# A change to a kernel

A Trainium2 kernel in Tile for eight cores. Each change is traced through the code before it is run; then its result is given, and at the end why.

## The inputs

From the reference program:

~~~python
kernel_name = 'mk_adaln_d1_jaxref_r8_82b8c5'
~~~

The reference program's inputs, by name, type and shape, before any split over the cores:

~~~text
L0_attn_x: bfloat16 [8, 512, 128]
L0_attn_W_qkv: bfloat16 [128, 3072]
L0_attn_W_out: bfloat16 [1024, 128]
L0_ffn_gate_w: bfloat16 [8, 128]
L0_ffn_expert_bias: bfloat16 [8]
L0_ffn_w_up: bfloat16 [8, 512, 128]
L0_ffn_w_down: bfloat16 [8, 128, 512]
L0_c: bfloat16 [8, 128]
L0_wmod: bfloat16 [128, 768]
~~~

## The kernel

This version passes the check below.

~~~python
import numpy as np
import ml_dtypes
import concourse.tile as tile
import concourse.bass as bass
from concourse import mybir
BF = mybir.dt.bfloat16
F32 = mybir.dt.float32
ACT = mybir.ActivationFunctionType
ALU = mybir.AluOpType
AX = mybir.AxisListType
NH = 16
NE = 8
def input_shard_spec():
    b = ("core_a", "core_b", "hbm")
    return {"L0_attn_x": (b, None, None), "L0_c": (b, None)}
def _rope_tables():
    p = np.arange(128)
    freq = 1.0 / 10000.0 ** (2.0 * ((p % 64) // 2) / 64.0)
    ang = np.arange(512)[None, :] * freq[:, None]
    cos = np.cos(ang)
    sin = np.sin(ang) * np.where(p % 2 == 0, -1.0, 1.0)[:, None]
    t = np.stack([cos, sin], axis=1).reshape(128, 2, 2, 256).transpose(0, 2, 1, 3)
    return np.ascontiguousarray(t).reshape(128, 1024).astype(ml_dtypes.bfloat16)
def kernel(tc, ins, outs):
    nc = tc.nc
    V, A, G, T = nc.vector, nc.scalar, nc.gpsimd, nc.tensor
    x, c = ins["L0_attn_x"], ins["L0_c"]
    wqkv, wout = ins["L0_attn_W_qkv"], ins["L0_attn_W_out"]
    gate, ebias = ins["L0_ffn_gate_w"], ins["L0_ffn_expert_bias"]
    wup, wdown, wmod = ins["L0_ffn_w_up"], ins["L0_ffn_w_down"], ins["L0_wmod"]
    out = outs[0]
    rope_d = nc.inline_tensor(_rope_tables(), name="rope_tab")
    with (
        tc.sbuf_pool(name="const", bufs=1) as cp,
        tc.sbuf_pool(name="work", bufs=2) as wp,
        tc.sbuf_pool(name="attn", bufs=3) as ap_,
        tc.psum_pool(name="pbig", bufs=2) as pbig,
        tc.psum_pool(name="pj", bufs=2) as pj,
        tc.psum_pool(name="pv", bufs=2) as pvp,
    ):
        def ct(shape, dt, name):
            return cp.tile(shape, dt, name=name)
        A.preload_act_table_set("natural_log_exp_and_others")
        ET = mybir.EngineType
        region = tc.manual_schedule(engines={ET.PE, ET.Activation, ET.DVE, ET.Pool, ET.SP})
        region.__enter__()
        xs = ct([128, 4, 128], BF, "xs")
        xv = x.rearrange("b (t p) h -> p (b t) h", p=128)
        nc.sync.dma_start(out=xs[:, 0:2, :], in_=xv[:, 0:2, :])
        cT = ct([128, 1], BF, "cT")
        nc.scalar.dma_start(out=cT[:], in_=c.rearrange("o p -> p o"))
        wqv = wqkv.rearrange("p (g n) -> p g n", g=3)
        wq = ct([128, 3, 1024], BF, "wq")
        wm = ct([128, 768], BF, "wm")
        rope = ct([128, 2, 2, 256], BF, "rope")
        rope_v = rope_d[:, :].rearrange("p (a b n) -> p a b n", a=2, b=2)
        nc.sync.dma_start(out=wq[:, 0:2, 0:512], in_=wqv[:, 0:2, 0:512])
        nc.scalar.dma_start(out=wm[:], in_=wmod[:, :])
        nc.sync.dma_start(out=rope[:, 0], in_=rope_v[:, 0])
        nc.sync.dma_start(out=wq[:, 2, :], in_=wqv[:, 2, :])
        nc.sync.dma_start(out=xs[:, 2:4, :], in_=xv[:, 2:4, :])
        nc.sync.dma_start(out=wq[:, 0:2, 512:1024], in_=wqv[:, 0:2, 512:1024])
        nc.sync.dma_start(out=rope[:, 1], in_=rope_v[:, 1])
        wo = ct([128, 8, 128], BF, "wo")
        nc.sync.dma_start(out=wo[:], in_=wout.rearrange("(k p) e -> p k e", p=128))
        gwb = ct([128, 8], BF, "gwb")
        with nc.allow_non_contiguous_dma("tiny gate weight"):
            nc.sync.dma_start(out=gwb[:], in_=gate.rearrange("e h -> h e"))
        ebb = ct([128, 8], BF, "ebb")
        nc.sync.dma_start(out=ebb[:], in_=ebias[:].unsqueeze(0).to_broadcast([128, 8]))
        wuT = ct([128, 1, 4096], BF, "wuT")
        nc.sync.dma_start_transpose(out=wuT[:], in_=wup.rearrange("e i h -> (e i) h"))
        wdT = ct([128, 4, 1024], BF, "wdT")
        nc.sync.dma_start_transpose(out=wdT[:], in_=wdown.rearrange("e h i -> (e h) i"))
        eps = ct([128, 1], F32, "eps")
        V.memset(eps[:], 1e-5)
        ones = ct([128, 128], BF, "ones")
        V.memset(ones[:], 1.0)
        onesf = ct([128, 128], F32, "onesf")
        V.memset(onesf[:], 1.0)
        mhalf = ct([128, 2], F32, "mhalf")
        V.memset(mhalf[:], -0.5)
        efull = ct([128, 8], F32, "efull")
        V.memset(efull[:], float(np.e))
        identb = ct([128, 128], BF, "identb")
        G.affine_select(out=identb[:], in_=ones[:], pattern=[[1, 128]], compare_op=ALU.is_equal,
                        fill=0.0, base=0, channel_multiplier=-1)
        vaug = ct([128, 4, NH, 65], BF, "vaug")
        G.memset(vaug[:, :, :, 64:65], 1.0)
        identf = ct([128, 128], F32, "identf")
        def r_act(var_ap, n, tag):
            r = wp.tile([128, n], F32, name="rstd", tag=tag)
            A.activation(out=r[:], in_=var_ap, func=ACT.Ln, bias=eps[:])
            A.activation(out=r[:], in_=r[:], func=ACT.Exp, scale=-0.5)
            return r
        def r_pool(var_ap, n, tag):
            r = wp.tile([128, n], F32, name="rstd", tag=tag)
            V.tensor_scalar(out=r[:], in0=var_ap, scalar1=1e-5, scalar2=None, op0=ALU.add)
            G.tensor_tensor(out=r[:], in0=r[:], in1=mhalf[:, 0:n], op=ALU.pow)
            return r
        hT = ct([128, 512], BF, "hT")
        def ln1_a(hf):
            mv = wp.tile([128, 2, 2], F32, name="mv1")
            for i in range(2):
                st = wp.tile([128, 6], F32, name="st1")
                V.bn_stats(out=st[:], in_=xs[:, 2 * hf + i, :])
                V.bn_aggr(out=mv[:, i, :], in_=st[:])
            return mv, r_act(mv[:, :, 1], 2, "r1")
        def ln1_b(hf, mv, r):
            tp = pj.tile([128, 2, 128], BF, name="tp1", tag="pj")
            for i in range(2):
                xn = wp.tile([128, 128], BF, name="xn1")
                V.tensor_scalar(out=xn[:], in0=xs[:, 2 * hf + i, :], scalar1=mv[:, i, 0:1],
                                scalar2=r[:, i : i + 1], op0=ALU.subtract, op1=ALU.mult)
                T.transpose(out=tp[:, i, :], in_=xn[:], identity=identb[:])
            return tp
        def ln1_c(hf, tp):
            V.tensor_scalar(out=hT[:, hf * 256 : hf * 256 + 256], in0=tp[:].rearrange("p a b -> p (a b)"),
                            scalar1=caT1[:], scalar2=saT, op0=ALU.mult, op1=ALU.add)
        cf = ct([128, 1], F32, "cf")
        th = ct([128, 1], F32, "th")
        sf = ct([128, 1], F32, "sf")
        shl = ct([128, 2], BF, "shl")
        A.activation(out=th[:], in_=cT[:], func=ACT.Exp, scale=-1.0)
        ln_mv, ln_r = ln1_a(0)
        V.tensor_copy(out=cf[:], in_=cT[:])
        V.tensor_scalar(out=th[:], in0=th[:], scalar1=1.0, scalar2=None, op0=ALU.add)
        V.reciprocal(out=th[:], in_=th[:])
        V.tensor_mul(out=sf[:], in0=cf[:], in1=th[:])
        V.tensor_copy(out=shl[:, 0:1], in_=sf[:])
        V.tensor_sub(out=shl[:, 1:2], in0=sf[:], in1=shl[:, 0:1])
        tp0 = ln1_b(0, ln_mv, ln_r)
        mps = pvp.tile([128, 6, 2], F32, name="mps", tag="pv")
        for j in range(6):
            T.matmul(out=mps[:, j, :], lhsT=wm[:, j * 128 : (j + 1) * 128], rhs=shl[:], start=True, stop=True)
        wsw = ct([128, 2, 1024], BF, "wsw")
        def swap(eng, i, c0, n):
            eng.tensor_copy(out=wsw[:, i, c0 : c0 + n].rearrange("p (c two) -> p c two", two=2),
                            in_=wq[:, i, c0 : c0 + n].rearrange("p (c two) -> p c two", two=2)[:, :, ::-1])
        modT = ct([128, 6], F32, "modT")
        V.reduce_sum(out=modT[:], in_=mps[:], axis=AX.X)
        caT1 = ct([128, 1], F32, "caT1")
        V.tensor_scalar(out=caT1[:], in0=modT[:, 1:2], scalar1=1.0, scalar2=None, op0=ALU.add)
        saT, sbT = modT[:, 0:1], modT[:, 3:4]
        ln1_c(0, tp0)
        swap(V, 0, 0, 128)
        swap(V, 1, 0, 128)
        for pr in range(1, 8):
            for i in range(2):
                swap(G, i, pr * 128, 128)
        qk = [ct([128, 2, 512], BF, f"qk{p}") for p in range(8)]
        def proj(pr, hf, add_eng):
            sl = slice(hf * 256, hf * 256 + 256)
            pa = pj.tile([128, 2, 256], F32, name="pa", tag="pj")
            pb = pj.tile([128, 2, 256], F32, name="pb", tag="pj")
            for i in range(2):
                T.matmul(out=pa[:, i, :], lhsT=wq[:, i, pr * 128 : pr * 128 + 128], rhs=hT[:, sl], start=True, stop=True)
            for i in range(2):
                T.matmul(out=pb[:, i, :], lhsT=wsw[:, i, pr * 128 : pr * 128 + 128], rhs=hT[:, sl], start=True, stop=True)
            t1 = ap_.tile([128, 2, 256], BF, name="t1")
            t2 = ap_.tile([128, 2, 256], BF, name="t2")
            V.tensor_mul(out=t1[:], in0=pa[:], in1=rope[:, hf, 0, :].unsqueeze(1).to_broadcast([128, 2, 256]))
            V.tensor_mul(out=t2[:], in0=pb[:], in1=rope[:, hf, 1, :].unsqueeze(1).to_broadcast([128, 2, 256]))
            add_eng.tensor_add(out=qk[pr][:, :, sl], in0=t1[:], in1=t2[:])
        def vproj(t, j):
            ps = pvp.tile([128, 8, 64], F32, name="vps", tag="pv")
            T.matmul(out=ps[:], lhsT=hT[:, t * 128 : t * 128 + 128],
                     rhs=wq[:, 2, j * 512 : j * 512 + 512], start=True, stop=True)
            A.copy(out=vaug[:, t, j * 8 : j * 8 + 8, 0:64], in_=ps[:])
        recs = ct([128, 2, 8, 4], F32, "recs")
        att = [ct([128, 2, 1024], BF, f"att{h}") for h in range(2)]
        def sT(pr, hf, kbs, ncol):
            q0 = hf * 256
            kq = qk[pr]
            s = pbig.tile([128, 2, 512], F32, name="sT", tag="big")
            off = 0
            for kb in kbs:
                qs = max(q0, kb * 128)
                n = q0 + 256 - qs
                for h in range(2):
                    r = slice(64 * h, 64 * h + 64)
                    T.matmul(out=s[:, h, off : off + n], lhsT=kq[r, 1, kb * 128 : kb * 128 + 128],
                             rhs=kq[r, 0, qs : qs + n], start=True, stop=True)
                off += n
            p = ap_.tile([128, 2, ncol], BF, name="pT", tag=f"p{ncol}")
            A.activation(out=p[:], in_=s[:, :, 0:ncol], func=ACT.Exp, scale=0.125)
            return p
        def mask(p2):
            v = p2[:].rearrange("p h (b q) -> p h b q", b=3)[:, :, 0:3:2, :]
            G.affine_select(out=v, in_=v, pattern=[[0, 2], [0, 2], [1, 128]], compare_op=ALU.is_ge,
                            fill=0.0, base=0, channel_multiplier=-1)
        def pv_mm(pr, hf, p1, p2):
            pv = pvp.tile([128, 4, 65], F32, name="pvt", tag="pv")
            for h in range(2):
                for i in range(2):
                    blocks = []
                    if hf == 1:
                        blocks += [(p1, 0 + i * 128, 0), (p1, 256 + i * 128, 1)]
                    blocks += [(p2, i * 128, 2 * hf)]
                    if i == 1:
                        blocks += [(p2, 256, 2 * hf + 1)]
                    for n, (pt, off, kb) in enumerate(blocks):
                        T.matmul(out=pv[:, 2 * h + i, :], lhsT=pt[:, h, off : off + 128],
                                 rhs=vaug[:, kb, 2 * pr + h, :], start=(n == 0), stop=(n == len(blocks) - 1))
            rc = recs[:, hf, pr, :]
            V.reciprocal(out=rc, in_=pv[:, :, 64])
            o = att[hf][:, :, pr * 128 : pr * 128 + 128].rearrange("p i (h d) -> p h i d", h=2)
            V.tensor_mul(out=o, in0=pv[:, :, 0:64].rearrange("p (h i) d -> p h i d", h=2),
                         in1=rc.rearrange("p (h i) -> p h i", h=2).unsqueeze(3).to_broadcast([128, 2, 2, 64]))
        sbc = ct([128, 2, 128], BF, "sbc")
        shf = ct([128, 2], F32, "shf")
        mb = ct([128, 4, 128], F32, "mb")
        sgn = ct([128, 2, 128], F32, "sgn")
        gcl = ct([128, 2, 128], F32, "gcl")
        gwf = ct([128, 8], F32, "gwf")
        ebf = ct([128, 8], F32, "ebf")
        cbT1 = ct([128, 1], F32, "cbT1")
        cb1_b = ct([128, 128], F32, "cb1_b")
        wog = ct([128, 8, 128], BF, "wog")
        ga_b, gb_b = gcl[:, 0, :], gcl[:, 1, :]
        sb_b = mb[:, 1, :]
        def consts1():
            V.tensor_copy(out=shf[:], in_=shl[:])
            for i in range(2):
                V.tensor_scalar(out=sbc[:, i, :], in0=ones[:], scalar1=shf[:, i : i + 1], scalar2=None, op0=ALU.mult)
            bps = pvp.tile([128, 512], F32, name="bps", tag="pv")
            for i in range(2):
                T.matmul(out=bps[:], lhsT=sbc[:, i, :], rhs=wm[:, 256:768], start=(i == 0), stop=(i == 1))
            A.copy(out=mb[:], in_=bps[:].rearrange("p (a b) -> p a b", a=4))
        def consts2():
            gts = mb[:, 0:4:3, :]
            V.tensor_scalar(out=sgn[:], in0=gts, scalar1=0.0, scalar2=2.0, op0=ALU.is_ge, op1=ALU.mult)
            V.tensor_scalar(out=sgn[:], in0=sgn[:], scalar1=-1.0, scalar2=None, op0=ALU.add)
            V.tensor_mul(out=gcl[:], in0=gts, in1=sgn[:])
            V.scalar_tensor_tensor(out=gcl[:], in0=gcl[:], scalar=0.25, in1=sgn[:], op0=ALU.max, op1=ALU.mult)
            V.tensor_scalar(out=cb1_b[:], in0=mb[:, 2, :], scalar1=1.0, scalar2=None, op0=ALU.add)
            V.tensor_scalar(out=cbT1[:], in0=modT[:, 4:5], scalar1=1.0, scalar2=None, op0=ALU.add)
            V.tensor_copy(out=gwf[:], in_=gwb[:])
            V.tensor_copy(out=ebf[:], in_=ebb[:])
            G.affine_select(out=identf[:], in_=onesf[:], pattern=[[1, 128]], compare_op=ALU.is_equal,
                            fill=0.0, base=0, channel_multiplier=-1)
        def consts3(k):
            V.tensor_mul(out=wog[:, 2 * k : 2 * k + 2, :], in0=wo[:, 2 * k : 2 * k + 2, :],
                         in1=ga_b.unsqueeze(1).to_broadcast([128, 2, 128]))
        h2b = ct([128, 512], BF, "h2b")
        base = ct([128, 4, 128], F32, "base")
        sw = ct([128, 4, 8], F32, "sw")
        x1s, xhs, ms, rs, lgs = {}, {}, {}, {}, {}
        def post_tp(t):
            hf, i = t // 2, t % 2
            aT = wp.tile([128, 8, 128], BF, name="aT")
            tp = pvp.tile([128, 8, 128], BF, name="atp", tag="pv")
            for k in range(8):
                T.transpose(out=tp[:, k, :], in_=att[hf][:, i, k * 128 : k * 128 + 128], identity=identb[:])
            if hf == 0:
                A.copy(out=aT[:], in_=tp[:])
            else:
                V.tensor_copy(out=aT[:], in_=tp[:])
            ms[t] = aT
        def post_wo(t):
            hf = t // 2
            aT = ms[t]
            ps = pvp.tile([128, 128], F32, name="wops", tag="pv")
            for k in range(8):
                T.matmul(out=ps[:], lhsT=aT[:, k, :], rhs=wog[:, k, :], start=(k == 0), stop=(k == 7))
            x1 = wp.tile([128, 128], F32, name="x1")
            V.tensor_add(out=x1[:], in0=ps[:], in1=xs[:, t, :])
            st = wp.tile([128, 6], F32, name="st2")
            mv = wp.tile([128, 2], F32, name="mv2")
            V.bn_stats(out=st[:], in_=x1[:])
            V.bn_aggr(out=mv[:], in_=st[:])
            r = (r_act if hf == 0 else r_pool)(mv[:, 1:2], 1, "r2")
            x1s[t], rs[t] = x1, (mv, r)
        def post_xh(t):
            mv, r = rs[t]
            xh = wp.tile([128, 128], F32, name="xh")
            V.tensor_scalar(out=xh[:], in0=x1s[t][:], scalar1=mv[:, 0:1], scalar2=r[:], op0=ALU.subtract, op1=ALU.mult)
            xhs[t] = xh
        def post_h2(t):
            xh = xhs[t]
            tp2 = pvp.tile([128, 128], F32, name="tp2", tag="pv")
            T.transpose(out=tp2[:], in_=xh[:], identity=identf[:])
            h2f = wp.tile([128, 128], F32, name="h2f")
            V.tensor_scalar(out=h2f[:], in0=tp2[:], scalar1=cbT1[:], scalar2=sbT, op0=ALU.mult, op1=ALU.add)
            V.tensor_copy(out=h2b[:, t * 128 : t * 128 + 128], in_=h2f[:])
            gp = pvp.tile([128, 8], F32, name="gp", tag="pv")
            T.matmul(out=gp[:], lhsT=h2f[:], rhs=gwf[:], start=True, stop=True)
            lgs[t] = gp
        def post_gate(t):
            hf = t // 2
            gp = lgs[t]
            lg = wp.tile([128, 8], F32, name="lg")
            V.tensor_add(out=lg[:], in0=gp[:], in1=ebf[:])
            m8 = wp.tile([128, 8], F32, name="m8")
            V.max(out=m8[:], in_=lg[:])
            ld = wp.tile([128, 8], F32, name="ld")
            V.tensor_scalar(out=ld[:], in0=lg[:], scalar1=m8[:, 0:1], scalar2=None, op0=ALU.subtract)
            ex = wp.tile([128, 8], F32, name="ex")
            if hf == 0:
                A.activation(out=ex[:], in_=ld[:], func=ACT.Exp)
            else:
                G.tensor_tensor(out=ex[:], in0=efull[:], in1=ld[:], op=ALU.pow)
            lgs[t] = (lg, m8, ex)
        def post_sw(t):
            lg, m8, ex = lgs[t]
            es = wp.tile([128, 2], F32, name="es")
            em = wp.tile([128, 8], F32, name="em")
            V.scalar_tensor_tensor(out=em[:], in0=lg[:], scalar=m8[:, 1:2], in1=ex[:], op0=ALU.is_ge, op1=ALU.mult)
            V.reduce_sum(out=es[:, 0:1], in_=ex[:], axis=AX.X)
            V.reduce_sum(out=es[:, 1:2], in_=em[:], axis=AX.X)
            V.scalar_tensor_tensor(out=es[:, 1:2], in0=es[:, 0:1], scalar=1e-6, in1=es[:, 1:2], op0=ALU.mult, op1=ALU.add)
            V.reciprocal(out=es[:, 0:1], in_=es[:, 1:2])
            V.tensor_scalar(out=sw[:, t, :], in0=em[:], scalar1=es[:, 0:1], scalar2=None, op0=ALU.mult)
        def post_base(t):
            h2 = wp.tile([128, 128], F32, name="h2")
            G.tensor_mul(out=h2[:], in0=xhs[t][:], in1=cb1_b[:])
            G.tensor_add(out=h2[:], in0=h2[:], in1=sb_b)
            G.tensor_mul(out=h2[:], in0=h2[:], in1=gb_b)
            G.tensor_add(out=base[:, t, :], in0=h2[:], in1=x1s[t][:])
        mine = [ct([128, 2, 128], BF, f"mine{h}") for h in range(2)]
        acc = [ct([128, 128], F32, f"acc{t}") for t in range(4)]
        def ffn_up(hf, e):
            up = pbig.tile([128, 4, 256], F32, name="up", tag="big")
            for k in range(4):
                o = e * 512 + k * 128
                T.matmul(out=up[:, k, :], lhsT=wuT[:, 0, o : o + 128], rhs=h2b[:, hf * 256 : hf * 256 + 256],
                         start=True, stop=True)
            hh = ap_.tile([128, 4, 256], BF, name="hh")
            A.activation(out=hh[:], in_=up[:], func=ACT.Gelu)
            return hh
        def ffn_down(hf, e, hh):
            for i in range(2):
                t = 2 * hf + i
                y = pj.tile([128, 128], F32, name="y", tag="pj")
                for k in range(4):
                    T.matmul(out=y[:], lhsT=hh[:, k, i * 128 : i * 128 + 128], rhs=wdT[:, k, e * 128 : e * 128 + 128],
                             start=(k == 0), stop=(k == 3))
                if e == 0:
                    V.tensor_scalar(out=acc[t][:], in0=y[:], scalar1=sw[:, t, 0:1], scalar2=None, op0=ALU.mult)
                else:
                    V.scalar_tensor_tensor(out=acc[t][:], in0=y[:], scalar=sw[:, t, e : e + 1], in1=acc[t][:],
                                           op0=ALU.mult, op1=ALU.add)
        def ln3_a(hf):
            mv = wp.tile([128, 2, 2], F32, name="mv3")
            for i in range(2):
                st = wp.tile([128, 6], F32, name="st3")
                V.bn_stats(out=st[:], in_=acc[2 * hf + i][:])
                V.bn_aggr(out=mv[:, i, :], in_=st[:])
            return mv, r_pool(mv[:, :, 1], 2, "r3")
        def ln3_b(hf, mv, r):
            for i in range(2):
                t = 2 * hf + i
                u = wp.tile([128, 128], F32, name="u")
                V.tensor_scalar(out=u[:], in0=acc[t][:], scalar1=mv[:, i, 0:1], scalar2=r[:, i : i + 1],
                                op0=ALU.subtract, op1=ALU.mult)
                V.tensor_mul(out=u[:], in0=u[:], in1=gb_b)
                V.tensor_add(out=mine[hf][:, i, :], in0=u[:], in1=base[:, t, :])
        every = [ct([128, 8, 256], BF, f"every{h}") for h in range(2)]
        ov = out.rearrange("r (t p) h -> p r t h", p=128)
        def exchange(hf):
            with tc.collective(replica_groups=[list(range(8))], shared_outs=[every[hf][:]], sems=1) as cc:
                (recv,) = cc.sems
                cc.remote_dma_broadcast_einops(every[hf][:], mine[hf][:].rearrange("p a b -> p (a b)"),
                                               remote_sem=recv, repeat="R p f -> S p R f")
                cc.wait_inc(recv, 16, acquire=[every[hf][:]])
            ev = every[hf][:].rearrange("p r (t h) -> p r t h", t=2)
            for r in range(2):
                eng = nc.sync if r == 0 else nc.scalar
                for i in range(2):
                    eng.dma_start(out=ov[:, 4 * r : 4 * r + 4, 2 * hf + i, :], in_=ev[:, 4 * r : 4 * r + 4, i, :])
        slots = [(pr, hf) for hf in range(2) for pr in range(8)]
        ln1B = {}
        def extra_pe(n):
            if n == 0:
                ln1B["a"] = ln1_a(1)
            if n == 1:
                ln1B["b"] = ln1_b(1, *ln1B["a"])
                ln1_c(1, ln1B["b"])
            if n == 2:
                consts1()
            if n == 3:
                consts2()
            if 3 <= n <= 6:
                vproj(2 + (n - 3) // 2, (n - 3) % 2)
            if 4 <= n <= 7:
                consts3(n - 4)
            if n == 9:
                post_tp(0)
            if n == 10:
                post_wo(0)
                post_tp(1)
            if n == 11:
                post_xh(0)
                post_wo(1)
            if n == 12:
                post_h2(0)
                post_xh(1)
                post_base(0)
            if n == 13:
                post_gate(0)
                post_h2(1)
            if n == 14:
                post_sw(0)
                post_gate(1)
                post_base(1)
            if n == 15:
                post_sw(1)
        proj(0, 0, V)
        proj(1, 0, V)
        vproj(0, 0)
        vproj(1, 0)
        ps = {}
        for n in range(17):
            if n < 16:
                pr, hf = slots[n]
                p1 = sT(pr, 1, [0, 1], 512) if hf == 1 else None
            if n + 2 < 16:
                proj(*slots[n + 2], V if n % 6 == 5 else G)
            if n < 16:
                p2 = sT(pr, hf, [2 * hf, 2 * hf + 1], 384)
                mask(p2)
                ps[n] = (pr, hf, p1, p2)
            if n == 0:
                vproj(0, 1)
                vproj(1, 1)
            if n >= 1:
                pv_mm(*ps.pop(n - 1))
            extra_pe(n)
        region.__exit__(None, None, None)
        region = tc.manual_schedule(engines={ET.PE, ET.Activation, ET.DVE})
        region.__enter__()
        postB = [
            lambda: (post_tp(2), post_tp(3)),
            lambda: (post_wo(2), post_wo(3)),
            lambda: (post_xh(2), post_xh(3), post_h2(2), post_h2(3)),
            lambda: (post_gate(2), post_gate(3)),
            lambda: (post_base(2), post_base(3), post_sw(2), post_sw(3)),
        ]
        seq = [(hf, e) for hf in range(2) for e in range(NE)]
        hhs = {}
        hhs[0] = ffn_up(0, 0)
        for n, (hf, e) in enumerate(seq):
            if n + 1 < len(seq):
                hhs[n + 1] = ffn_up(*seq[n + 1])
            if n < len(postB):
                postB[n]()
            ffn_down(hf, e, hhs.pop(n))
            if e == NE - 1:
                l3 = ln3_a(hf)
                ln3_b(hf, *l3)
                if hf == 0:
                    exchange(0)
        region.__exit__(None, None, None)
        exchange(1)
~~~

## The check

Each version is built for the chip and then run in the instruction-level simulator with its race detector on. The run must end, and the outputs must be finite and agree with the reference within bounds. A version can fail by a data race, a semaphore race, a deadlock, NaN or inf, wrong values, a read of memory that it has not written, or a refusal by the build. The simulator fills memory that was never written with NaN and refuses most reads of bytes that still belong to an earlier tile. Tile gives a tile its slot at its first write; tiles of one tag take their slots in the order in which the code first writes them, while other ready work may be reordered; a deadlock over slots is found when the kernel is built. The race detector takes semaphore waits and drains, with what follows from them, as order. Queue order serves between TensorE's matmuls and transposes, except in the row-tile case below; on another engine it does not order a compute instruction's write after an earlier compute instruction's read, whatever the distance. It also counts as data races, when nothing orders them, two engines on one PSUM bank and 32-partition quadrant, reads included; two matmuls from different row tiles of one tiling mode into one bank and quadrant; and two Pool instructions in which different Q7 cores both read or both write the same 16 partitions, the cores being counted from each operand's start partition. A wait on an engine's compute instruction covers its earlier compute instructions. Most reads of SBUF or PSUM bytes last written under another tensor's name are refused, padding included.

## Change 1, to the kernel above

~~~diff
--- before.py
+++ after.py
@@ -33,16 +33,16 @@
     with (
         tc.sbuf_pool(name="const", bufs=1) as cp,
         tc.sbuf_pool(name="work", bufs=2) as wp,
-        tc.sbuf_pool(name="attn", bufs=3) as ap_,
+        tc.sbuf_pool(name="attn", bufs=4) as ap_,
         tc.psum_pool(name="pbig", bufs=2) as pbig,
-        tc.psum_pool(name="pj", bufs=2) as pj,
-        tc.psum_pool(name="pv", bufs=2) as pvp,
+        tc.psum_pool(name="pj", bufs=3) as pj,
+        tc.psum_pool(name="pv", bufs=1) as pvp,
     ):
         def ct(shape, dt, name):
             return cp.tile(shape, dt, name=name)
         A.preload_act_table_set("natural_log_exp_and_others")
         ET = mybir.EngineType
-        region = tc.manual_schedule(engines={ET.PE, ET.Activation, ET.DVE, ET.Pool, ET.SP})
+        region = tc.manual_schedule(engines={ET.PE, ET.Activation, ET.DVE, ET.Pool})
         region.__enter__()
         xs = ct([128, 4, 128], BF, "xs")
         xv = x.rearrange("b (t p) h -> p (b t) h", p=128)
@@ -50,16 +50,17 @@
         cT = ct([128, 1], BF, "cT")
         nc.scalar.dma_start(out=cT[:], in_=c.rearrange("o p -> p o"))
         wqv = wqkv.rearrange("p (g n) -> p g n", g=3)
-        wq = ct([128, 3, 1024], BF, "wq")
+        wqk = [ct([128, 2, 512], BF, f"wqk{g}") for g in range(2)]
+        wv = ct([128, 1024], BF, "wv")
         wm = ct([128, 768], BF, "wm")
         rope = ct([128, 2, 2, 256], BF, "rope")
         rope_v = rope_d[:, :].rearrange("p (a b n) -> p a b n", a=2, b=2)
-        nc.sync.dma_start(out=wq[:, 0:2, 0:512], in_=wqv[:, 0:2, 0:512])
+        nc.sync.dma_start(out=wqk[0][:], in_=wqv[:, 0:2, 0:512])
         nc.scalar.dma_start(out=wm[:], in_=wmod[:, :])
         nc.sync.dma_start(out=rope[:, 0], in_=rope_v[:, 0])
-        nc.sync.dma_start(out=wq[:, 2, :], in_=wqv[:, 2, :])
+        nc.sync.dma_start(out=wv[:], in_=wqv[:, 2, :])
         nc.sync.dma_start(out=xs[:, 2:4, :], in_=xv[:, 2:4, :])
-        nc.sync.dma_start(out=wq[:, 0:2, 512:1024], in_=wqv[:, 0:2, 512:1024])
+        nc.sync.dma_start(out=wqk[1][:], in_=wqv[:, 0:2, 512:1024])
         nc.sync.dma_start(out=rope[:, 1], in_=rope_v[:, 1])
         wo = ct([128, 8, 128], BF, "wo")
         nc.sync.dma_start(out=wo[:], in_=wout.rearrange("(k p) e -> p k e", p=128))
@@ -82,6 +83,9 @@
         V.memset(mhalf[:], -0.5)
         efull = ct([128, 8], F32, "efull")
         V.memset(efull[:], float(np.e))
+        wps = pj.tile([128, 512], F32, name="wps", tag="pj")
+        for k in range(36):
+            T.matmul(out=wps[:, 0:128], lhsT=ones[:], rhs=ones[:], start=True, stop=True)
         identb = ct([128, 128], BF, "identb")
         G.affine_select(out=identb[:], in_=ones[:], pattern=[[1, 128]], compare_op=ALU.is_equal,
                         fill=0.0, base=0, channel_multiplier=-1)
@@ -122,50 +126,60 @@
         sf = ct([128, 1], F32, "sf")
         shl = ct([128, 2], BF, "shl")
         A.activation(out=th[:], in_=cT[:], func=ACT.Exp, scale=-1.0)
-        ln_mv, ln_r = ln1_a(0)
+        mv0 = wp.tile([128, 2, 2], F32, name="mv1")
+        sts = [wp.tile([128, 6], F32, name="st1") for i in range(2)]
+        V.bn_stats(out=sts[0][:], in_=xs[:, 0, :])
+        V.bn_stats(out=sts[1][:], in_=xs[:, 1, :])
+        V.bn_aggr(out=mv0[:, 0, :], in_=sts[0][:])
+        V.bn_aggr(out=mv0[:, 1, :], in_=sts[1][:])
+        r0 = r_act(mv0[:, :, 1], 2, "r1")
+        V.tensor_scalar(out=th[:], in0=th[:], scalar1=1.0, scalar2=None, op0=ALU.add)
         V.tensor_copy(out=cf[:], in_=cT[:])
-        V.tensor_scalar(out=th[:], in0=th[:], scalar1=1.0, scalar2=None, op0=ALU.add)
         V.reciprocal(out=th[:], in_=th[:])
         V.tensor_mul(out=sf[:], in0=cf[:], in1=th[:])
         V.tensor_copy(out=shl[:, 0:1], in_=sf[:])
         V.tensor_sub(out=shl[:, 1:2], in0=sf[:], in1=shl[:, 0:1])
-        tp0 = ln1_b(0, ln_mv, ln_r)
         mps = pvp.tile([128, 6, 2], F32, name="mps", tag="pv")
         for j in range(6):
             T.matmul(out=mps[:, j, :], lhsT=wm[:, j * 128 : (j + 1) * 128], rhs=shl[:], start=True, stop=True)
-        wsw = ct([128, 2, 1024], BF, "wsw")
-        def swap(eng, i, c0, n):
-            eng.tensor_copy(out=wsw[:, i, c0 : c0 + n].rearrange("p (c two) -> p c two", two=2),
-                            in_=wq[:, i, c0 : c0 + n].rearrange("p (c two) -> p c two", two=2)[:, :, ::-1])
+        tp0 = ln1_b(0, mv0, r0)
+        wsw = [ct([128, 2, 512], BF, f"wsw{g}") for g in range(2)]
+        def swap(eng, pr):
+            g, o = pr // 4, pr % 4 * 128
+            eng.tensor_copy(out=wsw[g][:, :, o : o + 128].rearrange("p i (c two) -> p i c two", two=2),
+                            in_=wqk[g][:, :, o : o + 128].rearrange("p i (c two) -> p i c two", two=2)[:, :, :, ::-1])
         modT = ct([128, 6], F32, "modT")
         V.reduce_sum(out=modT[:], in_=mps[:], axis=AX.X)
         caT1 = ct([128, 1], F32, "caT1")
         V.tensor_scalar(out=caT1[:], in0=modT[:, 1:2], scalar1=1.0, scalar2=None, op0=ALU.add)
         saT, sbT = modT[:, 0:1], modT[:, 3:4]
         ln1_c(0, tp0)
-        swap(V, 0, 0, 128)
-        swap(V, 1, 0, 128)
+        swap(V, 0)
         for pr in range(1, 8):
-            for i in range(2):
-                swap(G, i, pr * 128, 128)
+            swap(G, pr)
         qk = [ct([128, 2, 512], BF, f"qk{p}") for p in range(8)]
-        def proj(pr, hf, add_eng):
+        def proj(pr, hf, add_eng, act=False):
+            g, o = pr // 4, pr % 4 * 128
             sl = slice(hf * 256, hf * 256 + 256)
             pa = pj.tile([128, 2, 256], F32, name="pa", tag="pj")
             pb = pj.tile([128, 2, 256], F32, name="pb", tag="pj")
             for i in range(2):
-                T.matmul(out=pa[:, i, :], lhsT=wq[:, i, pr * 128 : pr * 128 + 128], rhs=hT[:, sl], start=True, stop=True)
-            for i in range(2):
-                T.matmul(out=pb[:, i, :], lhsT=wsw[:, i, pr * 128 : pr * 128 + 128], rhs=hT[:, sl], start=True, stop=True)
+                T.matmul(out=pa[:, i, :], lhsT=wqk[g][:, i, o : o + 128], rhs=hT[:, sl], start=True, stop=True)
+            for i in range(2):
+                T.matmul(out=pb[:, i, :], lhsT=wsw[g][:, i, o : o + 128], rhs=hT[:, sl], start=True, stop=True)
             t1 = ap_.tile([128, 2, 256], BF, name="t1")
             t2 = ap_.tile([128, 2, 256], BF, name="t2")
+            if act:
+                pc = ap_.tile([128, 2, 256], BF, name="pc")
+                A.copy(out=pc[:], in_=pa[:])
+                pa = pc
             V.tensor_mul(out=t1[:], in0=pa[:], in1=rope[:, hf, 0, :].unsqueeze(1).to_broadcast([128, 2, 256]))
             V.tensor_mul(out=t2[:], in0=pb[:], in1=rope[:, hf, 1, :].unsqueeze(1).to_broadcast([128, 2, 256]))
             add_eng.tensor_add(out=qk[pr][:, :, sl], in0=t1[:], in1=t2[:])
         def vproj(t, j):
-            ps = pvp.tile([128, 8, 64], F32, name="vps", tag="pv")
+            ps = pj.tile([128, 8, 64], F32, name="vps", tag="pj")
             T.matmul(out=ps[:], lhsT=hT[:, t * 128 : t * 128 + 128],
-                     rhs=wq[:, 2, j * 512 : j * 512 + 512], start=True, stop=True)
+                     rhs=wv[:, j * 512 : j * 512 + 512], start=True, stop=True)
             A.copy(out=vaug[:, t, j * 8 : j * 8 + 8, 0:64], in_=ps[:])
         recs = ct([128, 2, 8, 4], F32, "recs")
         att = [ct([128, 2, 1024], BF, f"att{h}") for h in range(2)]
@@ -216,14 +230,13 @@
         ebf = ct([128, 8], F32, "ebf")
         cbT1 = ct([128, 1], F32, "cbT1")
         cb1_b = ct([128, 128], F32, "cb1_b")
-        wog = ct([128, 8, 128], BF, "wog")
         ga_b, gb_b = gcl[:, 0, :], gcl[:, 1, :]
         sb_b = mb[:, 1, :]
         def consts1():
             V.tensor_copy(out=shf[:], in_=shl[:])
             for i in range(2):
                 V.tensor_scalar(out=sbc[:, i, :], in0=ones[:], scalar1=shf[:, i : i + 1], scalar2=None, op0=ALU.mult)
-            bps = pvp.tile([128, 512], F32, name="bps", tag="pv")
+            bps = pj.tile([128, 512], F32, name="bps", tag="pj")
             for i in range(2):
                 T.matmul(out=bps[:], lhsT=sbc[:, i, :], rhs=wm[:, 256:768], start=(i == 0), stop=(i == 1))
             A.copy(out=mb[:], in_=bps[:].rearrange("p (a b) -> p a b", a=4))
@@ -239,9 +252,6 @@
             V.tensor_copy(out=ebf[:], in_=ebb[:])
             G.affine_select(out=identf[:], in_=onesf[:], pattern=[[1, 128]], compare_op=ALU.is_equal,
                             fill=0.0, base=0, channel_multiplier=-1)
-        def consts3(k):
-            V.tensor_mul(out=wog[:, 2 * k : 2 * k + 2, :], in0=wo[:, 2 * k : 2 * k + 2, :],
-                         in1=ga_b.unsqueeze(1).to_broadcast([128, 2, 128]))
         h2b = ct([128, 512], BF, "h2b")
         base = ct([128, 4, 128], F32, "base")
         sw = ct([128, 4, 8], F32, "sw")
@@ -249,7 +259,7 @@
         def post_tp(t):
             hf, i = t // 2, t % 2
             aT = wp.tile([128, 8, 128], BF, name="aT")
-            tp = pvp.tile([128, 8, 128], BF, name="atp", tag="pv")
+            tp = (pj if t % 2 else pvp).tile([128, 8, 128], BF, name="atp", tag="pj" if t % 2 else "pv")
             for k in range(8):
                 T.transpose(out=tp[:, k, :], in_=att[hf][:, i, k * 128 : k * 128 + 128], identity=identb[:])
             if hf == 0:
@@ -260,11 +270,12 @@
         def post_wo(t):
             hf = t // 2
             aT = ms[t]
-            ps = pvp.tile([128, 128], F32, name="wops", tag="pv")
+            ps = (pj if t % 2 else pvp).tile([128, 128], F32, name="wops", tag="pj" if t % 2 else "pv")
             for k in range(8):
-                T.matmul(out=ps[:], lhsT=aT[:, k, :], rhs=wog[:, k, :], start=(k == 0), stop=(k == 7))
+                T.matmul(out=ps[:], lhsT=aT[:, k, :], rhs=wo[:, k, :], start=(k == 0), stop=(k == 7))
             x1 = wp.tile([128, 128], F32, name="x1")
-            V.tensor_add(out=x1[:], in0=ps[:], in1=xs[:, t, :])
+            V.tensor_mul(out=x1[:], in0=ps[:], in1=ga_b)
+            V.tensor_add(out=x1[:], in0=x1[:], in1=xs[:, t, :])
             st = wp.tile([128, 6], F32, name="st2")
             mv = wp.tile([128, 2], F32, name="mv2")
             V.bn_stats(out=st[:], in_=x1[:])
@@ -278,19 +289,19 @@
             xhs[t] = xh
         def post_h2(t):
             xh = xhs[t]
-            tp2 = pvp.tile([128, 128], F32, name="tp2", tag="pv")
+            tp2 = (pj if t % 2 else pvp).tile([128, 128], F32, name="tp2", tag="pj" if t % 2 else "pv")
             T.transpose(out=tp2[:], in_=xh[:], identity=identf[:])
             h2f = wp.tile([128, 128], F32, name="h2f")
             V.tensor_scalar(out=h2f[:], in0=tp2[:], scalar1=cbT1[:], scalar2=sbT, op0=ALU.mult, op1=ALU.add)
             V.tensor_copy(out=h2b[:, t * 128 : t * 128 + 128], in_=h2f[:])
-            gp = pvp.tile([128, 8], F32, name="gp", tag="pv")
+            gp = (pj if t % 2 else pvp).tile([128, 8], F32, name="gp", tag="pj" if t % 2 else "pv")
             T.matmul(out=gp[:], lhsT=h2f[:], rhs=gwf[:], start=True, stop=True)
-            lgs[t] = gp
+            lg = wp.tile([128, 8], F32, name="lg")
+            V.tensor_add(out=lg[:], in0=gp[:], in1=ebf[:])
+            lgs[t] = lg
         def post_gate(t):
             hf = t // 2
-            gp = lgs[t]
-            lg = wp.tile([128, 8], F32, name="lg")
-            V.tensor_add(out=lg[:], in0=gp[:], in1=ebf[:])
+            lg = lgs[t]
             m8 = wp.tile([128, 8], F32, name="m8")
             V.max(out=m8[:], in_=lg[:])
             ld = wp.tile([128, 8], F32, name="ld")
@@ -357,12 +368,10 @@
                 V.tensor_add(out=mine[hf][:, i, :], in0=u[:], in1=base[:, t, :])
         every = [ct([128, 8, 256], BF, f"every{h}") for h in range(2)]
         ov = out.rearrange("r (t p) h -> p r t h", p=128)
-        def exchange(hf):
-            with tc.collective(replica_groups=[list(range(8))], shared_outs=[every[hf][:]], sems=1) as cc:
-                (recv,) = cc.sems
-                cc.remote_dma_broadcast_einops(every[hf][:], mine[hf][:].rearrange("p a b -> p (a b)"),
-                                               remote_sem=recv, repeat="R p f -> S p R f")
-                cc.wait_inc(recv, 16, acquire=[every[hf][:]])
+        def exchange(cc, hf):
+            inc = cc.remote_dma_broadcast_einops(every[hf][:], mine[hf][:].rearrange("p a b -> p (a b)"),
+                                                 remote_sem=cc.sems[hf], repeat="R p f -> S p R f")
+            cc.wait_inc(cc.sems[hf], inc, acquire=[every[hf][:]])
             ev = every[hf][:].rearrange("p r (t h) -> p r t h", t=2)
             for r in range(2):
                 eng = nc.sync if r == 0 else nc.scalar
@@ -382,53 +391,53 @@
                 consts2()
             if 3 <= n <= 6:
                 vproj(2 + (n - 3) // 2, (n - 3) % 2)
-            if 4 <= n <= 7:
-                consts3(n - 4)
-            if n == 9:
+            if n == 10:
                 post_tp(0)
-            if n == 10:
+            if n == 11:
                 post_wo(0)
                 post_tp(1)
-            if n == 11:
+            if n == 12:
                 post_xh(0)
                 post_wo(1)
-            if n == 12:
+            if n == 13:
                 post_h2(0)
                 post_xh(1)
                 post_base(0)
-            if n == 13:
+            if n == 14:
                 post_gate(0)
                 post_h2(1)
-            if n == 14:
+            if n == 15:
                 post_sw(0)
                 post_gate(1)
                 post_base(1)
-            if n == 15:
+            if n == 16:
                 post_sw(1)
         proj(0, 0, V)
         proj(1, 0, V)
         vproj(0, 0)
         vproj(1, 0)
         ps = {}
-        for n in range(17):
+        for n in range(18):
             if n < 16:
                 pr, hf = slots[n]
-                p1 = sT(pr, 1, [0, 1], 512) if hf == 1 else None
+                if hf == 0:
+                    p1, p2 = None, sT(pr, 0, [0, 1], 384)
+                    mask(p2)
+                else:
+                    p1 = sT(pr, 1, [0, 1], 512)
             if n + 2 < 16:
-                proj(*slots[n + 2], V if n % 6 == 5 else G)
+                proj(*slots[n + 2], V if n % 6 == 5 else G, act=(n < 12 and n % 3 != 2))
             if n < 16:
-                p2 = sT(pr, hf, [2 * hf, 2 * hf + 1], 384)
-                mask(p2)
+                if hf == 1:
+                    p2 = sT(pr, 1, [2, 3], 384)
+                    mask(p2)
                 ps[n] = (pr, hf, p1, p2)
             if n == 0:
                 vproj(0, 1)
                 vproj(1, 1)
-            if n >= 1:
-                pv_mm(*ps.pop(n - 1))
+            if n >= 2:
+                pv_mm(*ps.pop(n - 2))
             extra_pe(n)
-        region.__exit__(None, None, None)
-        region = tc.manual_schedule(engines={ET.PE, ET.Activation, ET.DVE})
-        region.__enter__()
         postB = [
             lambda: (post_tp(2), post_tp(3)),
             lambda: (post_wo(2), post_wo(3)),
@@ -437,18 +446,16 @@
             lambda: (post_base(2), post_base(3), post_sw(2), post_sw(3)),
         ]
         seq = [(hf, e) for hf in range(2) for e in range(NE)]
-        hhs = {}
-        hhs[0] = ffn_up(0, 0)
-        for n, (hf, e) in enumerate(seq):
-            if n + 1 < len(seq):
-                hhs[n + 1] = ffn_up(*seq[n + 1])
-            if n < len(postB):
-                postB[n]()
-            ffn_down(hf, e, hhs.pop(n))
-            if e == NE - 1:
-                l3 = ln3_a(hf)
-                ln3_b(hf, *l3)
-                if hf == 0:
-                    exchange(0)
+        with tc.collective(replica_groups=[list(range(8))], shared_outs=[every[0][:], every[1][:]], sems=2) as cc:
+            hhs = {0: ffn_up(0, 0)}
+            for n, (hf, e) in enumerate(seq):
+                if n + 1 < len(seq):
+                    hhs[n + 1] = ffn_up(*seq[n + 1])
+                if n < len(postB):
+                    postB[n]()
+                ffn_down(hf, e, hhs.pop(n))
+                if e == NE - 1:
+                    l3 = ln3_a(hf)
+                    ln3_b(hf, *l3)
+                    exchange(cc, hf)
         region.__exit__(None, None, None)
-        exchange(1)
~~~

### Trace

1. The hunks, in order.
   - Pools: `attn` bufs 3 to 4, `pj` 2 to 3, `pv` 2 to 1. SP leaves the manual region.
   - `wq` splits into `wqk[0]`, `wqk[1]` and `wv`; DMAs follow.
   - 36 warm-up matmuls go into `wps`, tag `pj`.
   - The first layer norm is inlined, and `mps` now comes before `tp0`.
   - `wsw` splits in two; `swap` handles both `i` at once.
   - `proj` gains `act`, with a copy `pc`; `vproj` and `bps` move to `pj`.
   - `wog` and `consts3` go; `post_wo` multiplies by `ga_b`.
   - `post_*` tiles alternate `pv` and `pj` by parity of t; the `lg` add moves into `post_h2`.
   - `exchange` uses one collective with two semaphores; the `extra_pe` schedule shifts by one; `pv_mm` lags by two over 18 trips; one manual region covers everything.

2. PSUM space. `pbig` holds [128,2,512] F32, 4 KiB, two banks, times 2 gives 4 banks. `pj` has 3 and `pv` 1. The sum is 8 of 8 banks. `up` is [128,4,256] F32, 4 KiB, which also fits. `atp` is 8·128·2 = 2 KiB, one bank, in either pool.

3. SBUF growth. `attn` per slot: t1, t2 and pc 1 KiB each, p384 1.5 KiB, p512 2 KiB, hh 2 KiB; 8.5 KiB times 4 = 34 KiB. Constants are about wuT 8, wdT 8, vaug 8.1, qk 16, att 8, every 8, wsw 4, weights 6 and rope 2 KiB, with the rest under 25. The total is far below 208 KiB.

4. Weight splits. `wqk[pr // 4]` with `o = pr % 4 * 128`: pr=0 gives tile 0 columns 0–127, pr=3 gives 384–511, pr=7 gives tile 1 columns 384–511. The source columns 512:1024 match. `wv` is [128,1024], and `j*512` reaches 1024. `swap` uses p,i,64,2 reversed on the last dimension: a 4-D pattern including the partition. Pool writes and reads the same partitions 0–127, each core its own 16. Every pair has a swap before its `proj`: V for 0, G for 1–7.

5. Warm-up. `ones` is written by the memset first. `wps[:,0:128]` is written 36 times by PE and read by nobody. Does an unread tile block its slot? Its release depends on its accessors, all PE matmuls, so it frees. All are full-array tiles on one engine, so queue order serves.

6. The early norm. `sts` allocates two `st1` tiles from a two-buffer tag before either is written; later `ln1_a(1)` takes the next ones, after both `bn_aggr` reads. `mv0` has tag `mv1`, as its name sets it, so it shares that tag with `ln1_a`. `tp0` takes a `pj` slot, and `ln1_c` reads it after `caT1`. `mps` in `pv` is read by `reduce_sum`; PE issues `mps` before the `tp0` transposes, both depending on earlier V work. The V order is shl, then xn0 and xn1, then the `mps` reduce: no cycle. `identb` comes from G, issued earlier.

7. Slots of `pj` with 3 buffers, in first-write order: wps, tp0, then pa/pb of proj(0,0), pa/pb of proj(1,0), vps, vps. Each pa and pb has its readers issued inside the same `proj`, before the next tile. With `act`, `pa` is read by A, whose queue holds only earlier work plus this copy. The t1 multiply then reads `pc`, so V waits on A. Could A be waiting on V's later work? On trip n, A's order starts with exp of p1 (hf=1) or p2 (hf=0), then the copy where `act` is set, then, for hf=1, the exp of p2. The score matmuls need `qk[pr]`, completed two trips earlier. No wait points forward.

8. `pv` with one slot: tiles are mps, pvt per pair, atp(0), wops(0), tp2(0), gp(0), and later t=2 likewise. Each must finish reading before the next write is issued, in manual order. At trip 11: `pv_mm(9)` is read by V at once, then `post_wo(0)` writes wops, read by V, then `post_tp(1)` uses `pj`. At trip 13: `pv_mm(11)`, then tp2(0), read by `tensor_scalar`, then gp(0), read by the lg add, now inside `post_h2`. That move is what lets the single slot free before trip 14's pvt. In the old form `gp` would have lived across `pv_mm`; here nothing does.

9. `postB` pairs. `post_tp(2)` uses pv and `post_tp(3)` pj; each is copied by V directly. `post_wo(2)` and (3) likewise. `post_h2(2), post_h2(3)`: tp2 then gp in pv, then tp2 and gp in pj, readers inline. `y` takes `pj` afterwards.

10. The lag of two. `pv_mm(n-2)` at trip n: slots 0–15 are consumed at trips 2–17. Live p384 tiles at trip n are n, n-1 and n-2, three of 4 buffers. p512 likewise. `att[0]` is complete after `pv_mm` of slot 7, at trip 9; `post_tp(0)` at trip 10 is after it. `att[1]` needs slot 15 at trip 17, before `postB`. Does `vaug` for pairs 4–7 (j=1) arrive in time? vproj(0,1), vproj(1,1) run at n=0 and vproj(2..3) at n=3..6; hf=1 is first read at trip 10.

11. hf=0 trips: p2 is computed before `proj(n+2)`, using `qk[pr]` columns 0–255. At n=6, `proj(0,1)` needs hT's second half, written at n=1. At n=8, p1 needs kb 0,1, written by `proj(0, 0, V)` before the loop, and q from 256, written at n=6. Good.

12. work tiles with bufs=2. `x1`: x1(0) at 11, x1(1) at 12, x1(2) and x1(3) in postB[1]. x1(0) is read last by `post_base(0)` at trip 13, x1(1) at 15. `xh` follows the same. `lg`: lg(0) at 13, lg(1) at 14, `post_sw` at 15 and 16. lg(2) and lg(3) come in postB[2], after. `aT`: 10, 11, then postB[0], by which time `post_wo(0)` and (1) are issued. `h2f`, `m8`, `ex` are the same. `r2` for t=2 and t=3 follow `post_xh(0)` and (1).

13. `ffn_up(0,0)` and (0,1) read `h2b` 0:256, written at trips 13 and 14. `ffn_down(0,0)` reads `sw[:,0..1]`, done at 15 and 16. `ffn_up(1,0)` is issued at n=7, after postB[2].

14. `ga_b` is applied after the product: summing aT·wo and then scaling column e by ga[e] equals scaling wo's columns. `gcl` is written in `consts2` at n=3. V in place on `x1` is tracked, and rounding improves. `ps` is the only PSUM input.

15. Pool cores: `G` operands all start at partition 0. In the now longer manual region, Pool's order contains `post_base(2)`, (3) and the pow calls. `r_pool` in `post_wo(2)` waits on V; V's `post_xh(2)` waits on G. G's preceding work includes `post_base(1)` and masks, both fed earlier. `post_gate(2)` G pow precedes `post_base(2)`, and V's `post_sw` follows. In `ln3_a(0)` the same shape holds.

16. The collective. Before, each exchange had its own collective, one sem, and a wait of 16. Now `sems=2`, `cc.sems[hf]` and `inc` returned by the broadcast. Each semaphore sees one broadcast per core and one wait, so increments of exchange 1 cannot meet the wait of exchange 0. Is Pool, which is manual, blocked by the wait of exchange 0? G's work after it is the final `r_pool` for hf=1, fed by V, and then exchange 1. Peers send exchange 0 before waiting, so no cross-core cycle forms. The output DMAs on `nc.scalar` sit in A's manual order after Gelu of n=8 and ahead of `ffn_up(1,2)`; they delay but wait only for `every[0]`. `every[hf]` is written once, so no reuse race arises. Whether `inc` equals 16 depends on a builder return that is not printed; it is the builder's own count.

17. Weighing. No step gives a failure. The riskiest new access is the single `pv` slot, closed by `V.tensor_add(out=lg[:], in0=gp[:], in1=ebf[:])` inside `post_h2`; the next is the shared collective, closed by the separate `cc.sems[hf]`. The residual risk is the manual region's interplay with the collective. The forecast is a pass.

Verdict before the run: it passes the check (chance of passing: 77 in 100).

### Result

The version passed the check.

## Why change 1 passed

A near version deadlocked:

~~~text
concourse.bass_interp.DeadlockException: Deadlock detected!
Tile pvt_858 (needed by I-859, InstMatmult from kernel.py::214) is waiting for a slot of tag 'pv' of pool 'pv' (bufs=1); all of that tag's slots are held by gp_823.
If the tiles on a line above must be live at the same time, raise bufs= for their tag or give some of them another tag.
Core 0, ins I-860, InstMatmult from kernel.py::214 deadlocked waiting for instruction I-859, InstMatmult from kernel.py::214 to start in instruction I-860
Core 0, ins I-861, InstMatmult from kernel.py::214 deadlocked waiting for instruction I-860, InstMatmult from kernel.py::214 to start in instruction I-861
[cut]
~~~

From that version to this one (the hunks that bear on the fault; 9 others are left out):

~~~diff
--- before.py
+++ after.py
@@ -287,17 +290,17 @@
         def post_h2(t):
             xh = xhs[t]
-            tp2 = pvp.tile([128, 128], F32, name="tp2", tag="pv")
+            tp2 = (pj if t % 2 else pvp).tile([128, 128], F32, name="tp2", tag="pj" if t % 2 else "pv")
             T.transpose(out=tp2[:], in_=xh[:], identity=identf[:])
             h2f = wp.tile([128, 128], F32, name="h2f")
             V.tensor_scalar(out=h2f[:], in0=tp2[:], scalar1=cbT1[:], scalar2=sbT, op0=ALU.mult, op1=ALU.add)
             V.tensor_copy(out=h2b[:, t * 128 : t * 128 + 128], in_=h2f[:])
-            gp = pvp.tile([128, 8], F32, name="gp", tag="pv")
+            gp = (pj if t % 2 else pvp).tile([128, 8], F32, name="gp", tag="pj" if t % 2 else "pv")
             T.matmul(out=gp[:], lhsT=h2f[:], rhs=gwf[:], start=True, stop=True)
-            lgs[t] = gp
+            lg = wp.tile([128, 8], F32, name="lg")
+            V.tensor_add(out=lg[:], in0=gp[:], in1=ebf[:])
+            lgs[t] = lg
         def post_gate(t):
             hf = t // 2
-            gp = lgs[t]
-            lg = wp.tile([128, 8], F32, name="lg")
-            V.tensor_add(out=lg[:], in0=gp[:], in1=ebf[:])
+            lg = lgs[t]
             m8 = wp.tile([128, 8], F32, name="m8")
             V.max(out=m8[:], in_=lg[:])
~~~

The place most easily broken is the single slot of tag `pv`, cut to `bufs=1`. The rule comes from the message: a tile waits while all slots of its tag are held.

In the near version `post_h2(0)` at trip 12 writes `gp` in `pv`. Its only reader, the `V.tensor_add` into `lg`, stands in `post_gate(0)` at trip 13, behind that trip's `pv_mm`. The region fixes PE and DVE order, so `pvt` waits for `gp`'s slot. `V.reciprocal` waits for `pvt`, and the add that frees `gp` stands behind the reciprocal. The message names exactly this: `pvt_858` waiting, the slot held by `gp_823`. That these are the trip 12 and 13 tiles is likely, not printed.

The passing version puts `V.tensor_add(out=lg[:], in0=gp[:], in1=ebf[:])` inside `post_h2`, before the next `pv_mm`. The parity choice between `pj` and `pv` moves odd t off that slot, but would not by itself save `gp(0)`. Shifting the trips by one leaves a `pv_mm` between write and read, so it would not save it either (not run).

The first kernel kept the late add; its `bufs=2` gave `pvt` another slot. The near version yields no program; the version after change 1 passed the simulator.

On a chip. No chip run of this version is shown, and a pass in the simulator leaves that open.

The trace in hindsight. The forecast was right. Step 8 decided it: `gp` is read inside `post_h2`, where "In the old form `gp` would have lived across `pv_mm`"; the near run bears this out.

Step 16 places the output DMAs one call too late at "after Gelu of n=8 and ahead of `ffn_up(1,2)`", if n=8 is the trip. `exchange(cc, 0)` runs at n=7, after `ffn_up(1,0)`; the next call, at n=8, is `ffn_up(1,1)`.

Step 16 also left the value of `inc` to an unprinted builder return. A repeat push adds 2 from each of 8 senders, 16 in all. Here `cc.wait_inc` without `block_collective` executes nothing and holds no engine, so its question about Pool closes; accesses to `every[hf]` wait.

To carry over. When a PSUM tag drops to one slot under a manual schedule, check for each of its tiles that the last reader is issued before the next tile of that tag and its readers on the same engine.
